# A change to a kernel

A Trainium2 kernel in Tile for eight cores. Each change is traced through the code before it is run; then its result is given, and at the end why.

## The inputs

From the reference program:

~~~python
kernel_name = 'mk_seq_preln_d1_jaxref_r8_8ba3ef'
~~~

The reference program's inputs, by name, type and shape, before any split over the cores:

~~~text
L0_attn_x: bfloat16 [4, 1024, 128]
L0_attn_Wq: bfloat16 [128, 128]
L0_attn_bq: bfloat16 [128]
L0_attn_Wk: bfloat16 [128, 128]
L0_attn_bk: bfloat16 [128]
L0_attn_Wv: bfloat16 [128, 128]
L0_attn_bv: bfloat16 [128]
L0_attn_Wo: bfloat16 [128, 128]
L0_attn_bo: bfloat16 [128]
L0_ffn_Wg: bfloat16 [128, 8]
L0_ffn_Ws1: bfloat16 [128, 256]
L0_ffn_Ws3: bfloat16 [128, 256]
L0_ffn_Ws2: bfloat16 [256, 128]
L0_ffn_We1: bfloat16 [8, 128, 256]
L0_ffn_We3: bfloat16 [8, 128, 256]
L0_ffn_We2: bfloat16 [8, 256, 128]
~~~

## The kernel

This version passes the check below.

~~~python
from contextlib import ExitStack
import ml_dtypes
import numpy as np
from concourse import bass, mybir
BF = mybir.dt.bfloat16
FH = mybir.dt.float16
F32 = mybir.dt.float32
ACT = mybir.ActivationFunctionType
ALU = mybir.AluOpType
ENG = mybir.EngineType
EPS = 1e-5
H, NS = 16, 4
SAFE = 39000.0
Y_LAG = 4
SCALE = 1.0 / float(np.sqrt(8.0))
def input_shard_spec():
    return {"L0_attn_x": (("core_a", "core_b"), None, None)}
def kernel(tc, ins, outs):
    nc = tc.nc
    out = outs[0]
    x = ins["L0_attn_x"]
    par = nc.gpsimd.partition_id() & 1
    par_pe = {}
    k = np.arange(128)[:, None]
    i = np.arange(64)[None, :]
    masks = np.stack([np.where(k <= 2 * i + p, 1.0, 0.0) for p in range(2)], 0).astype(ml_dtypes.bfloat16)
    mask_d = nc.inline_tensor(masks, name="causal_masks")
    c = np.arange(256)[None, :]
    keeps = np.stack([np.where(c <= 2 * k + p, 1.0, 0.0) for p in range(2)], 0).astype(ml_dtypes.bfloat16)
    keep_d = nc.inline_tensor(keeps, name="causal_keep")
    k_scr = nc.dram_tensor("k_scr", [128, 1024], FH)
    q_scr = nc.dram_tensor("q_scr", [128, NS * 128], FH)
    v_scr = nc.dram_tensor("v_scr", [H, 1024, 8], BF)
    hm = np.zeros((128, H, 128), np.float16)
    for h in range(H):
        hm[8 * h : 8 * h + 8, h, :] = 1.0
    hm_d = nc.inline_tensor(hm, name="head_masks")
    with ExitStack() as st:
        cp = st.enter_context(tc.sbuf_pool(name="const", bufs=1))
        wk = st.enter_context(tc.sbuf_pool(name="work", bufs=2))
        pp = st.enter_context(tc.sbuf_pool(name="probs", bufs=12))
        sm = st.enter_context(tc.sbuf_pool(name="small", bufs=4))
        psS = st.enter_context(tc.psum_pool(name="psS", bufs=3))
        psA = st.enter_context(tc.psum_pool(name="psA", bufs=1))
        tl = st.enter_context(tc.sbuf_pool(name="tail", bufs=8))
        sl = st.enter_context(tc.sbuf_pool(name="slow", bufs=1))
        x4 = st.enter_context(tc.sbuf_pool(name="x2", bufs=1))
        x_sb = cp.tile([128, 8, 128], BF, name="x_sb")
        xv = x[0].rearrange("(s p) d -> p s d", p=128)
        identt = cp.tile([128, 128], BF, name="ident")
        idht = cp.tile([128, 128], FH, name="idh")
        ident, idh = identt[:], idht[:]
        wraw = cp.tile([128, 4, 128], BF, name="wraw")
        bqk = cp.tile([128, 2], BF, name="bqk")
        hmask = cp.tile([128, H, 128], FH, name="hmask")
        bvo = cp.tile([128, 2, 128], BF, name="bvo")
        cmask = cp.tile([128, 64], BF, name="cmask")
        xq = cp.tile([128, NS, 128], BF, name="xq")
        wg = cp.tile([128, 8], BF, name="wg")
        w1 = cp.tile([128, 9, 256], BF, name="w1")
        w3 = cp.tile([128, 9, 256], BF, name="w3")
        w2 = cp.tile([128, 9, 2, 128], BF, name="w2")
        def attn_in(nm):
            return ins["L0_attn_" + nm]
        def ffn_in(nm):
            return ins["L0_ffn_" + nm]
        nc.sync.dma_start(out=x_sb[:, 0:2, :], in_=xv[:, 0:2, :])
        nc.scalar.dma_start(out=wraw[:, 0, :], in_=attn_in("Wq")[:, :])
        nc.sync.dma_start(out=wraw[:, 1, :], in_=attn_in("Wk")[:, :])
        nc.sync.dma_start(out=bqk[:, 0:1], in_=attn_in("bq")[:, None])
        nc.sync.dma_start(out=bqk[:, 1:2], in_=attn_in("bk")[:, None])
        nc.sync.dma_start(out=x_sb[:, 2:4, :], in_=xv[:, 2:4, :])
        nc.sync.dma_start(out=hmask[:, 0:8, :], in_=hm_d[:, 0:8, :])
        nc.sync.dma_start(out=hmask[:, 8:16, :], in_=hm_d[:, 8:16, :])
        nc.sync.dma_start(out=wraw[:, 2, :], in_=attn_in("Wv")[:, :])
        nc.sync.dma_start(out=bvo[:, 0, :], in_=attn_in("bv")[None, :].to_broadcast([128, 128]))
        nc.sync.dma_start(out=x_sb[:, 4:8, :], in_=xv[:, 4:8, :])
        nc.sync.dma_start(out=wraw[:, 3, :], in_=attn_in("Wo")[:, :])
        nc.sync.dma_start(out=bvo[:, 1, :], in_=attn_in("bo")[None, :].to_broadcast([128, 128]))
        nc.sync.dma_start(out=wg[:], in_=ffn_in("Wg")[:, :])
        nc.sync.dma_start(out=w1[:, 8, :], in_=ffn_in("Ws1")[:, :])
        nc.sync.dma_start(out=w3[:, 8, :], in_=ffn_in("Ws3")[:, :])
        nc.sync.dma_start(out=w2[:, 8], in_=ffn_in("Ws2").rearrange("(c f) d -> f c d", f=128))
        nc.sync.dma_start(out=w1[:, 0:8, :], in_=ffn_in("We1").rearrange("e d f -> d e f"))
        nc.sync.dma_start(out=w3[:, 0:8, :], in_=ffn_in("We3").rearrange("e d f -> d e f"))
        for c in range(2):
            nc.sync.dma_start(out=w2[:, 0:8, c, :], in_=ffn_in("We2").rearrange("e (c f) d -> c f e d", f=128)[c])
        nhalf = cp.tile([128, 8], F32, name="nhalf")
        inv_e = cp.tile([128, 8], F32, name="inv_e")
        qall = cp.tile([128, NS, 128], FH, name="qall")
        ones = cp.tile([128, 128], FH, name="ones")
        same_head = cp.tile([128, 128], FH, name="same_head")
        aslow = cp.tile([128, NS, H, 8], FH, name="aslow")
        flag = cp.tile([128, 1], mybir.dt.int32, name="flag")
        aall = cp.tile([128, NS, H, 8], FH, name="aall")
        vaug = cp.tile([128, 8, H, 9], BF, name="vaug")
        bqkf = cp.tile([128, 2], F32, name="bqkf")
        wT = cp.tile([128, 3, 128], BF, name="wT")
        woT = cp.tile([128, 128], FH, name="woT")
        epst = cp.tile([128, 1], F32, name="epst")
        xn = cp.tile([128, 8, 128], FH, name="xn")
        xT = cp.tile([128, 8, 128], FH, name="xT")
        kT = cp.tile([128, 8, 128], FH, name="kT")
        qm = [cp.tile([128, H, 128], FH, name=f"qm{j}") for j in range(NS)]
        mv = cp.tile([128, 8, 2], F32, name="mv")
        rstd = cp.tile([128, 8], F32, name="rstd")
        xb = cp.tile([128, NS, 128], F32, name="xb")
        osb = [cp.tile([128, 128], BF, name=f"osb{j}") for j in range(NS)]
        every = [cp.tile([128, 8, 128], BF, name=f"every{j}") for j in range(NS)]
        xTq = xT[:].rearrange("p s t -> p (s t)").rearrange("p (j i t) -> p j i t", j=NS, t=2)
        sched = ExitStack()
        sched.enter_context(tc.manual_schedule(engines={ENG.PE, ENG.Activation, ENG.DVE, ENG.Pool}))
        def bn(src, mvt):
            stt = sm.tile([128, 6], F32, name="bnst")
            nc.vector.bn_stats(stt[:], src)
            nc.vector.bn_aggr(mvt, stt[:])
        sts = {}
        def p_stats1(j):
            sts[j] = sm.tile([128, 2, 6], F32, name="bnst2")
            for n in range(2):
                nc.vector.bn_stats(sts[j][:, n, :], x_sb[:, 2 * j + n, :])
        def p_stats2(j):
            for n in range(2):
                nc.vector.bn_aggr(mv[:, 2 * j + n, :], sts[j][:, n, :])
        def p_stats(j):
            p_stats1(j)
            p_stats2(j)
        def p_rstd_pool(j):
            sl = slice(2 * j, 2 * j + 2)
            ve = sm.tile([128, 2], F32, name="ve")
            nc.vector.tensor_scalar_add(ve[:], mv[:, sl, 1], EPS)
            nc.gpsimd.tensor_tensor(rstd[:, sl], ve[:], nhalf[:, 0:2], ALU.pow)
        def p_xn(j, eng):
            for s in (2 * j, 2 * j + 1):
                eng.tensor_scalar(xn[:, s, :], x_sb[:, s, :], mv[:, s, 0:1], rstd[:, s : s + 1], ALU.subtract, ALU.mult)
        def p_slot():
            return psA.tile([128, 512], F32, tag="misc", name="pro")
        def p_xT_mm(j, slot=None):
            pt = (p_slot() if slot is None else slot)[:, 0:128].bitcast(FH).rearrange("p (s t) -> p s t", s=2)
            for s in (2 * j, 2 * j + 1):
                nc.tensor.transpose(pt[:, s - 2 * j, :], xn[:, s, :], idh)
            return pt
        def p_xT_cp(j, pt):
            nc.vector.tensor_copy(xT[:, 2 * j : 2 * j + 2, :], pt)
        def p_qk_mm(j, slot=None):
            pk = (p_slot() if slot is None else slot)
            nc.tensor.matmul(pk[:, 0:128], wT[:, 0, :], xTq[:, j, :, bass.ds(par_pe[0], 1)], start=True, stop=True)
            nc.tensor.matmul(pk[:, 256:512], wT[:, 1, :], xT[:, 2 * j : 2 * j + 2, :], start=True, stop=True)
            return pk
        def p_qk_cp(j, pk):
            nc.vector.tensor_scalar_add(qall[:, j, :], pk[:, 0:128], bqkf[:, 0:1])
        def p_kT(j, pk, eng):
            kp = pk[:, 256:512].rearrange("p (s t) -> p s t", s=2)
            kt = kT[:, 2 * j : 2 * j + 2, :]
            if eng is nc.scalar:
                nc.scalar.activation(kt, kp, ACT.Identity, bias=bqkf[:, 1:2])
            else:
                eng.tensor_scalar_add(kt, kp, bqkf[:, 1:2])
        def p_qm(j, eng, h0, n):
            eng.tensor_tensor(qm[j][:, h0 : h0 + n, :], qall[:, j, :].unsqueeze(1).to_broadcast([128, n, 128]), hmask[:, h0 : h0 + n, :], ALU.mult)
        def p_v_mm(j, slot=None):
            pv_ = (p_slot() if slot is None else slot)[:, 256:512].rearrange("p (s t) -> p s t", s=2)
            for s in (2 * j, 2 * j + 1):
                nc.tensor.matmul(pv_[:, s - 2 * j, :], xT[:, s, :], wT[:, 2, :], start=True, stop=True)
            return pv_
        def p_v_cp(j, pv_):
            for s in (2 * j, 2 * j + 1):
                nc.vector.tensor_tensor(
                    vaug[:, s, :, 0:8],
                    pv_[:, s - 2 * j, :].rearrange("p (h d) -> p h d", h=H),
                    bvo[:, 0, :].rearrange("p (h d) -> p h d", h=H),
                    ALU.add,
                )
        def p_wT_mm(n, slot=None):
            pw = (p_slot() if slot is None else slot)[:, 128:192].bitcast(BF)
            nc.tensor.transpose(pw, wraw[:, n, :], ident)
            return pw
        def p_wT_cp(n, pw):
            nc.vector.tensor_copy(woT[:] if n == 3 else wT[:, n, :], pw)
        units = []
        for j in range(NS):
            order = [2 * j, 2 * j + 1] + list(range(2 * j))
            for kb in order:
                if kb == 2 * j + 1:
                    units.append((j, kb, list(range(16)), 64))
                else:
                    units.append((j, kb, list(range(8)), 0))
                    units.append((j, kb, list(range(8, 16)), 0))
        n_u = len(units)
        s_tiles, p_tiles, pv_t = {}, {}, {}
        last_of = {j: max(u for u in range(n_u) if units[u][0] == j) for j in range(NS)}
        pv_left = {j: sum(len(un[2]) for un in units if un[0] == j) for j in range(NS)}
        pv_first = {j: True for j in range(NS)}
        def e_qk(u):
            j, kb, heads, c0 = units[u]
            n = len(heads)
            s = psS.tile([128, 1024], F32, tag="S", name="S")
            s_tiles[u] = s
            for g in range(2):
                hs = heads[g * n // 2 : (g + 1) * n // 2]
                nc.tensor.matmul(
                    s[:, 512 * g : 512 * (g + 1)], kT[:, kb, :], qm[j][:, hs[0] : hs[-1] + 1, c0:128], start=True, stop=True
                )
        def e_exp(u):
            j, kb, heads, c0 = units[u]
            n, w = len(heads), 128 - c0
            p = pp.tile([128, n, w], BF, tag="P", name="P")
            p_tiles[u] = p
            nc.scalar.activation(p[:], s_tiles.pop(u)[:].rearrange("p (h q) -> p h q", h=n), ACT.Exp, scale=SCALE)
            if kb >= 2 * j:
                for g in range(0, n, 8):
                    ph = p[:, g : g + 8, 0:64]
                    nc.gpsimd.tensor_tensor(ph, ph, cmask[:].unsqueeze(1).to_broadcast([128, 8, 64]), ALU.mult)
        def e_pv(u):
            j, kb, heads, c0 = units[u]
            if j not in pv_t:
                pv_t[j] = psA.tile([128, H, 9], F32, tag="pv", name="pv")
            p = p_tiles.pop(u)
            for a, h in enumerate(heads):
                pv_left[j] -= 1
                nc.tensor.matmul(
                    pv_t[j][c0:128, h, :], p[:, a, :], vaug[:, kb, h, :], start=pv_first[j], stop=pv_left[j] == 0, skip_group_check=True
                )
                pv_first[j] = False
        x1s, x2Ts, ys = {}, {}, {}
        def normalise(j):
            pv = pv_t[j]
            rl = sm.tile([128, H], F32, name="rl")
            return [
                lambda: nc.vector.reciprocal(rl[:], pv[:, :, 8]),
                lambda: nc.vector.tensor_tensor(aall[:, j], pv[:, :, 0:8], rl[:].unsqueeze(2).to_broadcast([128, H, 8]), ALU.mult),
            ]
        gates, wlast, scaled_Ts = {}, [], []
        def e_gate(key):
            gates[key][0] -= 1
            if gates[key][0]:
                return
            _, pg, ex = gates.pop(key)
            nc.scalar.activation(ex[:], pg[:, :, 0:2], ACT.Exp, scale=-1.0)
        def g_slot_post(js, tag, last):
            n, j0 = len(js), js[0]
            def bank(shape, dt, name):
                return psA.tile(shape, dt, tag=tag, name=name)
            def small(shape, name):
                return sm.tile(shape, F32, name=name + str(n))
            yield [lambda: patch(j0, n)]
            pt = bank([128, n, 128], FH, "pat")
            for i in range(n):
                nc.tensor.transpose(pt[:, i, :], aall[:, j0 + i].rearrange("p h d -> p (h d)"), idh)
            yield None
            aT = wk.tile([128, n, 128], FH, name=f"aT{n}")
            yield [lambda: nc.vector.tensor_copy(aT[:], pt[:])]
            po = bank([128, n, 128], F32, "po")
            for i in range(n):
                nc.tensor.matmul(po[:, i, :], aT[:, i, :], woT[:], start=True, stop=True)
            yield None
            x1 = x4.tile([128, n, 128], F32, name=f"x1_{n}")
            mv2 = small([128, n, 2], "mv2")
            stt = small([128, n, 6], "bnst")
            ve = small([128, n], "ve2")
            for i in range(n):
                x1s[j0 + i] = x1[:, i, :]
            yield (
                [lambda: nc.vector.tensor_tensor(x1[:], po[:], xb[:, j0 : j0 + n, :], ALU.add)]
                + [lambda i=i: nc.vector.bn_stats(stt[:, i, :], x1[:, i, :]) for i in range(n)]
                + [lambda i=i: nc.vector.bn_aggr(mv2[:, i, :], stt[:, i, :]) for i in range(n)]
                + [lambda: nc.vector.tensor_scalar_add(ve[:], mv2[:, :, 1], EPS)]
            )
            r2 = small([128, n], "r2")
            nc.gpsimd.tensor_tensor(r2[:], ve[:], nhalf[:, 0:n], ALU.pow)
            yield None
            if not last:
                yield []
                yield None
            xn2 = wk.tile([128, n, 128], FH, name=f"xn2_{n}")
            yield [
                lambda i=i: nc.vector.tensor_scalar(
                    xn2[:, i, :], x1[:, i, :], mv2[:, i, 0:1], r2[:, i : i + 1], ALU.subtract, ALU.mult
                )
                for i in range(n)
            ]
            pt2 = bank([128, n, 128], FH, "pt2")
            for i in range(n):
                nc.tensor.transpose(pt2[:, i, :], xn2[:, i, :], idh)
            yield None
            x2T = x4.tile([128, n, 9, 128], FH, name=f"x2T{n}")
            for i in range(n):
                x2Ts[j0 + i] = x2T[:, i]
            yield [lambda: nc.vector.tensor_copy(x2T[:, :, 8, :], pt2[:])]
            pg = bank([128, n, 8], F32, "pg")
            for i in range(n):
                nc.tensor.matmul(pg[:, i, :], x2T[:, i, 8, :], wg[:], start=True, stop=True)
            yield None
            ex = small([128, n, 2], "ex")
            m8 = small([128, n, 8], "m8")
            mt = small([128, n, 8], "mt")
            rest = small([128, n, 8], "rest")
            keep = small([128, n, 8], "keep")
            k0 = small([128, n, 8], "k0")
            k1 = small([128, n, 8], "k1")
            den = small([128, n], "den")
            rden = small([128, n], "rden")
            wgt = sm.tile([128, n, 8], F32 if last else FH, name=f"wgt{n}")
            lg = small([128, n, 8], "lg")
            def wide(t, c):
                return t[:, :, c : c + 1].to_broadcast([128, n, 8])
            first = [lambda: nc.vector.tensor_copy(lg[:], pg[:])]
            first += [lambda i=i: nc.vector.max(m8[:, i, :], lg[:, i, :]) for i in range(n)]
            if last:
                first.append(lambda: nc.gpsimd.tensor_tensor(ex[:, 0], inv_e[:, 0:2], m8[:, 0, 0:2], ALU.pow))
            else:
                gates[tag] = [2, m8, ex]
            first += [lambda: nc.vector.memset(mt[:, :, 2:8], 3.0e38), lambda: nc.vector.tensor_copy(mt[:, :, 0:2], m8[:, :, 0:2])]
            first += [lambda i=i: nc.vector.match_replace(rest[:, i, :], mt[:, i, :], lg[:, i, :], -3.0e38) for i in range(n)]
            first += [
                lambda: nc.vector.tensor_tensor(keep[:], lg[:], rest[:], ALU.is_gt),
                lambda: nc.vector.tensor_tensor(k0[:], lg[:], wide(m8, 0), ALU.is_equal),
                lambda: nc.vector.tensor_tensor(k0[:], k0[:], keep[:], ALU.mult),
                lambda: nc.vector.tensor_tensor(k1[:], keep[:], k0[:], ALU.subtract),
            ]
            if last:
                for i in range(0, len(first), 2):
                    yield first[i : i + 2]
                    yield None
            else:
                yield first
                yield None
            if not last:
                yield []
                yield None
            ops = [
                lambda: nc.vector.tensor_scalar(ex[:], ex[:], 1.0e37, 1.0, ALU.min, ALU.add),
                lambda: nc.vector.tensor_tensor(den[:], ex[:, :, 0], ex[:, :, 1], ALU.add),
                *([lambda: nc.vector.tensor_scalar_mul(den[:], den[:], 3.0)] if last else []),
                lambda: nc.vector.tensor_tensor(k0[:], k0[:], wide(ex, 1), ALU.mult),
                lambda: nc.vector.tensor_tensor(k1[:], k1[:], wide(ex, 0), ALU.mult),
                lambda: nc.vector.reciprocal(rden[:], den[:]),
                lambda: nc.vector.tensor_tensor(k0[:], k0[:], k1[:], ALU.add),
                lambda: nc.vector.tensor_tensor(wgt[:], k0[:], rden[:].unsqueeze(2).to_broadcast([128, n, 8]), ALU.mult),
            ]
            if last:
                wlast.append(wgt)
                for i in range(0, len(ops), 2):
                    yield ops[i : i + 2]
                    yield None
                return
            xs = [x4.tile([128, 8, 128], FH, name=f"xs{i}") for i in range(n)]
            def scaled(i, c, eng):
                es = slice(4 * c, 4 * c + 4)
                eng.tensor_tensor(
                    xs[i][:, es, :],
                    xn2[:, i, :].unsqueeze(1).to_broadcast([128, 4, 128]),
                    wgt[:, i, es].unsqueeze(2).to_broadcast([128, 4, 128]),
                    ALU.mult,
                )
            def half(i, c, pt3):
                nc.vector.tensor_copy(x2T[:, i, 4 * c : 4 * c + 4, :], pt3[:, 4 * c : 4 * c + 4, :])
            def scaled_T(i):
                if i < 2:
                    pt3 = bank([128, 8, 128], FH, "pt3")
                else:
                    pt3 = psS.tile([128, 8, 128], FH, tag="S", name="pt3")
                for e in range(8):
                    nc.tensor.transpose(pt3[:, e, :], xs[i][:, e, :], idh)
                return [lambda c=c: half(i, c, pt3) for c in range(2)]
            yield ops
            yield None
            yield [lambda c=c: scaled(0, c, nc.vector) for c in range(2)] + [
                lambda i=i, c=c: scaled(i, c, nc.gpsimd) for i in range(1, n) for c in range(2)
            ]
            scaled_Ts.extend(lambda i=i: scaled_T(i) for i in range(n))
            yield None
        def mm_h(o, j, e):
            for f in range(2):
                nc.tensor.matmul(o[:, f, :], w1[:, e, 128 * f : 128 * f + 128], x2Ts[j][:, 8, :], start=True, stop=True)
        def mm_g(o, j, e):
            for f in range(2):
                nc.tensor.matmul(o[:, f, :], w3[:, e, 128 * f : 128 * f + 128], x2Ts[j][:, 8 if j == NS - 1 else e, :], start=True, stop=True)
        pairs = [(j, 8) for j in range(NS - 2)] + [(j, e) for j in range(NS - 2) for e in range(8)]
        pairs += [(NS - 1, 8), (NS - 2, 8)] + [(j, e + n) for e in range(0, 8, 4) for j in (NS - 1, NS - 2) for n in range(4)]
        jobs = [pairs[i : i + 2] for i in range(0, len(pairs), 2)]
        j_tiles, j_silu, j_prod = {}, {}, {}
        def f_hg(k):
            s = psS.tile([128, 2, 2, 2, 128], F32, tag="S", name="hgw")
            j_tiles[k] = s
            for n, (j, e) in enumerate(jobs[k]):
                mm_h(s[:, 0, n], j, e)
            for n, (j, e) in enumerate(jobs[k]):
                mm_g(s[:, 1, n], j, e)
        def f_silu(k):
            a = tl.tile([128, 2, 2, 128], BF, tag="tsilu", name="tsilu")
            j_silu[k] = a
            nc.scalar.activation(a[:], j_tiles[k][:, 0], ACT.Silu)
        def f_prod(k):
            b = tl.tile([128, 2, 2, 128], BF, tag="tprod", name="tprod")
            j_prod[k] = b
            if k in on_pool:
                gs = tl.tile([128, 2, 2, 128], BF, tag="tgate", name="tgate")
                nc.scalar.copy(gs[:], j_tiles.pop(k)[:, 1])
                nc.gpsimd.tensor_tensor(b[:], gs[:], j_silu.pop(k)[:], ALU.mult)
            else:
                nc.vector.tensor_tensor(b[:], j_tiles.pop(k)[:, 1], j_silu.pop(k)[:], ALU.mult)
        def y_at(j, e):
            if j < NS - 1 or e == 8:
                if "all" not in y_t:
                    y_t["all"] = psA.tile([128, NS, 128], F32, tag="misc", name="yall")
                return "all", y_t["all"][:, j, :]
            if "last" not in y_t:
                y_t["last"] = psA.tile([128, 4, 128], F32, tag="pv", name="ylast")
            return e, y_t["last"][:, e % 4, :]
        def f_y(k):
            b = j_prod.pop(k)
            for n, (j, e) in enumerate(jobs[k]):
                key, dst = y_at(j, e)
                if key == "all":
                    y_left[0] -= 1
                    first, final = key not in y_open, not y_left[0]
                    y_open.add(key)
                else:
                    first = final = True
                for f in range(2):
                    nc.tensor.matmul(
                        dst, b[:, n, f, :], w2[:, e, f, :], start=first and f == 0, stop=final and f == 1, skip_group_check=True
                    )
        acc = {}
        def f_out(k):
            for j, e in jobs[k]:
                if j < NS - 1 and e == 7:
                    nc.vector.scalar_tensor_tensor(osb[j][:], y_t["all"][:, j, :], 1.0 / 3.0, x1s[j], ALU.mult, ALU.add)
                    send(j)
                elif j == NS - 1:
                    src = y_at(j, e)[1]
                    prev = x1s[j] if e == 8 else acc[0][:]
                    sc = 1.0 / 3.0 if e == 8 else wlast[0][:, 0, e : e + 1]
                    if e == 7:
                        dst = osb[j]
                    else:
                        dst = tl.tile([128, 128], F32, tag="acc", name="acc")
                    acc[0] = dst
                    nc.vector.scalar_tensor_tensor(dst[:], src, sc, prev, ALU.mult, ALU.add)
                    if e == 7:
                        send(j)
        y_t, y_open = {}, set()
        y_left = [sum(j < NS - 1 or e == 8 for j, e in pairs)]
        on_pool = {4, 6, 8, 10, 12, 14}
        def stage(name, queue):
            r = pe_phase(name, queue)
            if state[name] == "dve" and queue:
                r = pe_phase(name, queue)
            return r
        def phase2():
            while posts:
                for op in stage("posts", posts):
                    op()
                for key in list(gates):
                    e_gate(key)
            for dl, v in sorted(pend_pv):
                e_pv(v)
                if v == n_u - 2:
                    for op in scaled_Ts[0]():
                        op()
            f_hg(1)
            tail = [g_slot_post([NS - 1], "pv", True)]
            state["tail"] = "dve"
            n_j = len(jobs)
            for op in normalise(NS - 1):
                op()
            done_y = done_out = 0
            k = 0
            while done_out < n_j:
                outs_ready = done_y
                for _ in range(2):
                    if done_y < n_j and (done_y <= k - Y_LAG or k >= n_j):
                        f_y(done_y)
                        done_y += 1
                if 2 <= k < n_j:
                    f_hg(k)
                chain = []
                if k == 5:
                    chain = scaled_Ts[2]()
                chain3 = stage("tail", tail)
                if k == 0:
                    chain = scaled_Ts[1]()
                if k < n_j:
                    f_silu(k)
                while done_out < outs_ready:
                    f_out(done_out)
                    done_out += 1
                for op in chain3:
                    op()
                if k < n_j:
                    f_prod(k)
                for op in chain:
                    op()
                k += 1
        ov = out.rearrange("b (j p t) d -> j p b t d", j=NS, t=2)
        def send(j):
            inc = cc.remote_dma_broadcast_einops(every[j][:], osb[j][:], remote_sem=cc.sems[j], repeat="R p f -> S p R f")
            cc.wait_inc(cc.sems[j], inc, acquire=[every[j][:]])
            nc.sync.dma_start(out=ov[j], in_=every[j][:].rearrange("p (b t) d -> p b t d", t=2))
        cc = st.enter_context(tc.collective(replica_groups=[list(range(8))], shared_outs=[e[:] for e in every], sems=NS))
        warm = cp.tile([128, 512], FH, name="warm")
        par_pe[0] = nc.tensor.partition_id() & 1
        nc.vector.memset(warm[:], 0.0)
        nc.vector.memset(epst[:], EPS)
        nc.gpsimd.memset(ident, 1.0)
        nc.gpsimd.affine_select(ident, ident, pattern=[[-1, 128]], compare_op=ALU.is_equal, fill=0.0, base=0, channel_multiplier=1)
        nc.gpsimd.tensor_copy(idh, ident)
        nc.gpsimd.memset(nhalf[:], -0.5)
        nc.gpsimd.memset(inv_e[:], float(np.exp(-1.0)))
        nc.gpsimd.dma_start(out=cmask[:], in_=mask_d[bass.ds(par, 1), :, :].rearrange("o k i -> (o k) i"))
        nc.gpsimd.tensor_copy(bqkf[:], bqk[:])
        wps = psA.tile([128, 512], F32, tag="pv", name="wps")
        def warm_up(n, w=512):
            for _ in range(n):
                nc.tensor.matmul(wps[:, 0:w], warm[:, 0:128], warm[:, 0:w], start=True, stop=True)
        warm_up(4)
        p_stats(0)
        sd = sm.tile([128, 2], F32, name="sd")
        nc.scalar.activation(sd[:], mv[:, 0:2, 1], ACT.Sqrt, bias=epst[:])
        nc.vector.reciprocal(rstd[:, 0:2], sd[:])
        pw = psS.tile([128, 2, 128], BF, tag="S", name="pwqk")
        for n in range(2):
            nc.tensor.transpose(pw[:, n, :], wraw[:, n, :], ident)
        warm_up(7, 128)
        nc.scalar.copy(wT[:, 0:2, :], pw[:])
        nc.scalar.preload_act_table(ACT.Exp)
        p_xn(0, nc.vector)
        p_stats1(1)
        pt = p_xT_mm(0)
        warm_up(4, 128)
        p_xT_cp(0, pt)
        p_stats2(1)
        p_rstd_pool(1)
        nc.gpsimd.memset(vaug[:, :, :, 8:9], 1.0)
        nc.gpsimd.memset(ones[:], 1.0)
        nc.gpsimd.tensor_copy(same_head[:].rearrange("p (h d) -> p h d", d=8), hmask[:, :, 0:8])
        nc.gpsimd.dma_start(
            out=xq[:], in_=x[0].rearrange("(j p t) d -> p j t d", p=128, t=2)[:, :, bass.ds(par, 1), :].rearrange("p j t d -> p j (t d)")
        )
        pk = p_qk_mm(0)
        warm_up(4)
        p_qk_cp(0, pk)
        p_kT(0, pk, nc.scalar)
        p_qm(0, nc.vector, 0, 4)
        p_qm(0, nc.vector, 4, 4)
        e_qk(0)
        p_xn(1, nc.vector)
        pt = p_xT_mm(1)
        p_qm(0, nc.vector, 8, 8)
        e_qk(1)
        p_xT_cp(1, pt)
        pk1 = p_qk_mm(1)
        p_stats(2)
        p_rstd_pool(2)
        p_qk_cp(1, pk1)
        p_qm(1, nc.vector, 0, 4)
        p_qm(1, nc.vector, 4, 4)
        def slow_attention():
            gp, ve = nc.gpsimd, nc.vector
            bad = nc.values_load(flag[0:1, 0:1], engines=[ENG.Pool, ENG.DVE, ENG.SP], min_val=0, max_val=1)
            with tc.If(bad > 0):
                keep = sl.tile([128, 256], BF, name="skeep")
                gp.dma_start(out=keep[:], in_=keep_d[bass.ds(par, 1), :, :].rearrange("o k i -> (o k) i"))
                neg = sl.tile([128, 256], F32, name="sneg")
                ve.tensor_scalar(neg[:], keep[:], 9.0e15, -9.0e15, ALU.mult, ALU.add)
                nc.sync.dma_start(out=k_scr[:, :], in_=kT[:].rearrange("p s t -> p (s t)"))
                nc.sync.dma_start(out=q_scr[:, :], in_=qall[:].rearrange("p j i -> p (j i)"))
                for s in range(8):
                    nc.sync.dma_start(out=v_scr[:, 128 * s : 128 * s + 128, :].rearrange("h k d -> k h d"), in_=vaug[:, s, :, 0:8])
                for j in range(NS):
                    n = 256 * (j + 1)
                    qt = sl.tile([128, 128], FH, name="sqt")
                    nc.sync.dma_start(out=qt[:], in_=q_scr[:, 128 * j : 128 * j + 128].rearrange("d i -> i d"))
                    for h0 in range(0, H, 4):
                        sc = sl.tile([128, 4, 1024], F32, name="ssc")
                        m = sl.tile([128, 4], F32, name="sm")
                        l = sl.tile([128, 4], F32, name="sl")
                        oc = sl.tile([128, NS, 32], F32, name="soc")
                        o = sl.tile([128, 32], F32, name="so")
                        for c in range(j + 1):
                            ks = slice(256 * c, 256 * c + 256)
                            big = sl.tile([128, 32, 256], F32, name="sbig")
                            for d0 in (0, 16):
                                kb = sl.tile([128, 16, 256], FH, tag="skv", name="skb")
                                r0 = 8 * h0 + d0
                                nc.sync.dma_start(out=kb[:], in_=k_scr[r0 : r0 + 16, ks].unsqueeze(0).to_broadcast([128, 16, 256]))
                                qh = qt[:, r0 : r0 + 16].unsqueeze(2).to_broadcast([128, 16, 256])
                                gp.tensor_tensor(big[:, d0 : d0 + 16, :], kb[:], qh, ALU.mult)
                            ve.tensor_reduce(
                                sc[:, :, ks], big[:].rearrange("p (h d) k -> p h k d", d=8), mybir.AxisListType.X, ALU.add
                            )
                        gp.tensor_scalar_mul(sc[:, :, 0:n], sc[:, :, 0:n], SCALE)
                        dg = sc[:, :, n - 256 : n]
                        gp.tensor_tensor(dg, dg, keep[:].unsqueeze(1).to_broadcast([128, 4, 256]), ALU.mult)
                        gp.tensor_tensor(dg, dg, neg[:].unsqueeze(1).to_broadcast([128, 4, 256]), ALU.add)
                        ve.tensor_reduce(m[:], sc[:, :, 0:n], mybir.AxisListType.X, ALU.max)
                        mb = m[:].unsqueeze(2).to_broadcast([128, 4, n])
                        gp.tensor_tensor(sc[:, :, 0:n], mb, sc[:, :, 0:n], ALU.subtract)
                        gp.tensor_tensor(sc[:, :, 0:n], inv_e[:, 0:1].unsqueeze(2).to_broadcast([128, 4, n]), sc[:, :, 0:n], ALU.pow)
                        ve.tensor_reduce(l[:], sc[:, :, 0:n], mybir.AxisListType.X, ALU.add)
                        ve.reciprocal(l[:], l[:])
                        for c in range(j + 1):
                            ks = slice(256 * c, 256 * c + 256)
                            big = sl.tile([128, 32, 256], F32, name="sbig")
                            for i in range(4):
                                vb = sl.tile([128, 256, 8], BF, tag="skv", name="svb")
                                nc.sync.dma_start(out=vb[:], in_=v_scr[h0 + i, ks, :].unsqueeze(0).to_broadcast([128, 256, 8]))
                                gp.tensor_tensor(
                                    big[:, 8 * i : 8 * i + 8, :],
                                    vb[:].rearrange("p k d -> p d k"),
                                    sc[:, i, ks].unsqueeze(1).to_broadcast([128, 8, 256]),
                                    ALU.mult,
                                )
                            ve.tensor_reduce(oc[:, c, :], big[:], mybir.AxisListType.X, ALU.add)
                        ve.tensor_reduce(o[:], oc[:, 0 : j + 1, :].rearrange("p c x -> p x c"), mybir.AxisListType.X, ALU.add)
                        ve.tensor_tensor(
                            aslow[:, j, h0 : h0 + 4, :],
                            o[:].rearrange("p (h d) -> p h d", d=8),
                            l[:].unsqueeze(2).to_broadcast([128, 4, 8]),
                            ALU.mult,
                        )
        def patch(j0, n):
            nc.vector.copy_predicated(
                aall[:, j0 : j0 + n].rearrange("p j h d -> p (j h d)"),
                flag[:].to_broadcast([128, 128 * n]),
                aslow[:, j0 : j0 + n].rearrange("p j h d -> p (j h d)"),
            )
        def g_prologue():
            yield []
            yield None
            yield [lambda: p_qm(1, nc.vector, 8, 8), lambda: p_xn(2, nc.vector)]
            slot = p_slot()
            pt2 = p_xT_mm(2, slot)
            pw = p_wT_mm(2, slot)
            yield None
            yield [lambda: p_xT_cp(2, pt2), lambda: p_wT_cp(2, pw), lambda: p_stats1(3)]
            pk2 = p_qk_mm(2)
            yield None
            yield [lambda: p_qk_cp(2, pk2), lambda: p_kT(2, pk2, nc.vector), lambda: p_stats2(3), lambda: p_rstd_pool(3)]
            pvp0 = p_v_mm(0)
            yield None
            yield [lambda: p_v_cp(0, pvp0), lambda: p_qm(2, nc.vector, 0, 4)]
            pvp1 = p_v_mm(1)
            yield None
            yield [lambda: p_v_cp(1, pvp1), lambda: p_qm(2, nc.vector, 4, 4)]
            pw = p_wT_mm(3)
            yield None
            yield [lambda: p_wT_cp(3, pw), lambda: p_qm(2, nc.vector, 8, 8)]
            pvp2 = p_v_mm(2)
            yield None
            yield [lambda: p_v_cp(2, pvp2), lambda: p_xn(3, nc.vector)]
            yield None
            yield []
            pt3 = p_xT_mm(3)
            yield None
            yield [lambda: p_xT_cp(3, pt3)]
            pk3 = p_qk_mm(3)
            yield None
            yield [lambda: p_qk_cp(3, pk3), lambda: p_kT(3, pk3, nc.vector)]
            pvp3 = p_v_mm(3)
            yield None
            yield [lambda: p_v_cp(3, pvp3), lambda: p_qm(3, nc.vector, 0, 4)]
            yield None
            yield [lambda: p_qm(3, nc.vector, 4, 4)]
            yield None
            nc.gpsimd.tensor_tensor(xb[:], xq[:], bvo[:, 1, :].unsqueeze(1).to_broadcast([128, NS, 128]), ALU.add)
            sqk = cp.tile([128, 8, 128], FH, name="sqk")
            sqq = cp.tile([128, NS, 128], FH, name="sqq")
            nmx = cp.tile([128, 3], F32, name="nmx")
            okt = cp.tile([128, 1], FH, name="okt")
            nc.gpsimd.memset(aslow[:], 0.0)
            yield [lambda: p_qm(3, nc.vector, 8, 8), lambda: nc.vector.tensor_tensor(sqk[:], kT[:], kT[:], ALU.mult)]
            yield None
            yield [lambda: nc.vector.tensor_tensor(sqq[:], qall[:], qall[:], ALU.mult)]
            for i, rhs in enumerate((sqk[:, 0:4, :], sqk[:, 4:8, :], sqq[:])):
                nm = p_slot()
                nc.tensor.matmul(nm[:], same_head[:], rhs, start=True, stop=True)
                yield None
                yield [lambda nm=nm, i=i: nc.vector.tensor_reduce(nmx[:, i : i + 1], nm[:], mybir.AxisListType.X, ALU.max)]
            yield None
            yield [
                lambda: nc.vector.tensor_tensor(nmx[:, 0:1], nmx[:, 0:1], nmx[:, 1:2], ALU.max),
                lambda: nc.vector.tensor_tensor(nmx[:, 0:1], nmx[:, 0:1], nmx[:, 2:3], ALU.mult),
                lambda: nc.vector.tensor_scalar(okt[:], nmx[:, 0:1], SAFE, None, ALU.is_le),
            ]
            cnt = p_slot()
            nc.tensor.matmul(cnt[:, 0:1], ones[:], okt[:], start=True, stop=True)
            yield None
            yield [lambda: nc.vector.tensor_scalar(flag[:], cnt[:, 0:1], 127.5, None, ALU.is_lt)]
            yield None
        def resume(queue):
            while queue:
                r = next(queue[0], "end")
                if r != "end":
                    return r
                queue.pop(0)
            return None
        def weave(streams):
            streams = [list(x) for x in streams if x]
            while streams:
                for x in streams:
                    x.pop(0)()
                streams = [x for x in streams if x]
        pros, posts = [g_prologue()], []
        pend_pv, fin = [], []
        state = {"pros": "dve", "posts": "dve"}
        def pe_phase(name, queue):
            if state[name] == "pe" and queue:
                resume(queue)
                state[name] = "dve"
                return []
            if queue:
                r = resume(queue)
                if queue:
                    state[name] = "pe"
                return r or []
            return []
        for u in range(n_u):
            e_exp(u)
            if u == 1:
                p_kT(1, pk1, nc.scalar)
            if u == max(v for v in range(n_u) if units[v][1] == 2 * NS - 1):
                slow_attention()
            for key in list(gates):
                e_gate(key)
            if u + 2 < n_u:
                e_qk(u + 2)
            streams = [normalise(j) for j in fin]
            if NS - 2 in fin:
                posts.append(g_slot_post(list(range(NS - 1)), "misc", False))
            fin = []
            post_ops = pe_phase("posts", posts)
            if state["posts"] == "dve" and posts:
                post_ops = pe_phase("posts", posts)
            pro_ops = pe_phase("pros", pros)
            if state["pros"] == "dve" and pros:
                pro_ops = pe_phase("pros", pros)
            weave([[f for x in streams for f in x]])
            weave([pro_ops])
            weave([post_ops])
            c0 = units[u][3]
            diag = units[u][1] >= 2 * units[u][0]
            pend_pv.append((u + (5 if u < 3 else 6 + (c0 > 0) if diag else 3 if u < n_u - 6 else 2), u))
            for dl, v in sorted(pend_pv):
                if dl <= u:
                    e_pv(v)
                    pend_pv.remove((dl, v))
                    if pv_left[units[v][0]] == 0 and units[v][0] < NS - 1:
                        fin.append(units[v][0])
            if u == n_u - 2:
                f_hg(0)
        nc.scalar.preload_act_table_set("silu_and_others")
        phase2()
        sched.close()
~~~

## The check

Each version is built for the chip and then run in the instruction-level simulator with its race detector on. The run must end, and the outputs must be finite and agree with the reference within bounds. A version can fail by a data race, a semaphore race, a deadlock, NaN or inf, wrong values, a read of memory that it has not written, or a refusal by the build. The simulator fills memory that was never written with NaN and refuses most reads of bytes that still belong to an earlier tile. Tile gives a tile its slot at its first write; tiles of one tag take their slots in the order in which the code first writes them, while other ready work may be reordered; a deadlock over slots is found when the kernel is built.

## Change 1, to the kernel above

~~~diff
--- before.py
+++ after.py
@@ -678,12 +678,16 @@
                 nc.tensor.matmul(nm[:], same_head[:], rhs, start=True, stop=True)
                 yield None
                 yield [lambda nm=nm, i=i: nc.vector.tensor_reduce(nmx[:, i : i + 1], nm[:], mybir.AxisListType.X, ALU.max)]
+                yield None
+                yield []
             yield None
             yield [
                 lambda: nc.vector.tensor_tensor(nmx[:, 0:1], nmx[:, 0:1], nmx[:, 1:2], ALU.max),
                 lambda: nc.vector.tensor_tensor(nmx[:, 0:1], nmx[:, 0:1], nmx[:, 2:3], ALU.mult),
                 lambda: nc.vector.tensor_scalar(okt[:], nmx[:, 0:1], SAFE, None, ALU.is_le),
             ]
+            yield None
+            yield []
             cnt = p_slot()
             nc.tensor.matmul(cnt[:, 0:1], ones[:], okt[:], start=True, stop=True)
             yield None
~~~

### Trace

1. The diff, hunk by hunk.
 - Inside the loop over `sqk[:, 0:4, :]`, `sqk[:, 4:8, :]`, `sqq[:]`: `yield None` and `yield []` are added after each reduce into `nmx[:, i:i+1]`. This makes three extra pairs. Touched: the timing of the `misc` slots `nm` and of `nmx`.
 - After the list that writes `okt`: one more `yield None`, `yield []` before `cnt = p_slot()`. Touched: the timing of `cnt` (tag `misc`) and of `flag`.
 No shape, pool, tag, index or operand changes.

2. How the generator is driven. `state["pros"]` starts as "dve". At u=0, `pe_phase` resumes once, receives list 0 and sets "pe". At u=1 it is in "pe": it resumes up to a `None`, sets "dve", and the second call receives list 1. Every later u consumes one `None` and one list. As list and `None` alternate strictly, list k is emitted at u=k by `weave([pro_ops])`. The additions keep that alternation: reduce list, None, [], None, next list.

3. Unit numbers. For each j, `order` gives kb=2j (two units), kb=2j+1 (one) and 2j earlier blocks of two units each, so 3+4j units.
 - j=0: 0–2; j=1: 3–9; j=2: 10–20; j=3: 21–35. `n_u` is 36.
 - For j=3: kb=6 is u=21 and 22, and kb=7 is u=23. The test `units[v][1] == 2 * NS - 1` therefore selects 23, and `slow_attention()` is traced in trip u=23.

4. Lists of `g_prologue` up to the loop: 0 empty; 1 qm(1) and xn(2); 2 xT_cp(2); 3 qk_cp(2); 4 v_cp(0); 5 v_cp(1); 6 wT_cp(3); 7 v_cp(2) and xn(3); 8 empty; 9 xT_cp(3); 10 qk_cp(3); 11 v_cp(3); 12 qm(3,4,4); 13 qm(3,8,8) and `sqk`; 14 `sqq`.
 Before the change: reduces at 15, 16, 17; `okt` at 18; `flag` at 19. That is four trips before u=23.

5. After the change: reduce 0 at 15, empty 16; reduce 1 at 17, empty 18; reduce 2 at 19, empty 20; max, mult and `okt` at 21; empty 22. At u=23 the first resume emits `nc.tensor.matmul(cnt[:, 0:1], ones[:], okt[:], ...)` and the second returns the list with `nc.vector.tensor_scalar(flag[:], cnt[:, 0:1], 127.5, None, ALU.is_lt)`. That list runs in `weave([pro_ops])` of trip 23.

6. Which comes first within trip 23? The body order is `e_exp(u)`, the `slow_attention()` test, the gates, `e_qk(u + 2)`, `normalise`, the posts phase, the pros phase, then the weaves. So `nc.values_load(flag[0:1, 0:1], engines=[ENG.Pool, ENG.DVE, ENG.SP], ...)` is traced before the `cnt` matmul and before the write of `flag`.

7. Does another line write `flag` earlier? `flag = cp.tile([128, 1], mybir.dt.int32, name="flag")` only names the tile. No memset, DMA or copy names it; the other uses are the read in `values_load` and the read in `patch`. Dependencies are drawn from the accesses traced so far, so the load has no producer to wait for; the later write can at most be ordered behind it as write-after-read. `manual_schedule` includes DVE and Pool, so on DVE the load stands ahead of the `tensor_scalar` in the queue. The load thus reads bytes that nobody has written, on every schedule.

8. Could the reordering of other work save it? SP is outside the manual list, but its load is still the earlier access to `flag`, and DVE and Pool read at their fixed places as well. It cannot.

9. Remaining places: the `misc` bank. Is the prologue still using it when the posts start? Last PVs of j=2: unit 20 is due at 20+3=23, and diagonal unit 12 at 12+7=19. So `fin` holds 2 after trip 23 and `posts` is filled at u=24, whose first list is `patch`. The first bank of the posts, `pat`, is taken at u=25, after `cnt` and its reader of trip 23. The order over the single slot stays consistent, with no cycle. `patch` at u=24 also follows the write of `flag` at 23, so that reader is sound.

10. `aslow`: `nc.gpsimd.memset(aslow[:], 0.0)` is emitted in the resume that leads to list 13, still before u=23. `kT`, `qall` and `vaug` are complete by list 11. The slow branch lacks nothing except its condition.

11. Weighing. The certain fault is that the read of `flag` by `values_load` in trip 23 precedes its only write in the same trip. Whether the build notices the unwritten tile or the simulator meets the fill bytes, it is a read of memory never written. Wrong values through a branch taken on garbage would come only later. The forecast is failure as an unwritten read.

Verdict before the run: it reads memory that it has not written, or goes out of bounds (chance of passing: 3 in 100).

### Result

The version read memory that it had not written, or went out of bounds.

~~~text
concourse.bass_interp.WorkerFailure: Worker process crashed during simulation: 1 (exit code 1), 2 (exit code 1), 3 (exit code 1), 4 (exit code 1), 5 (exit code 1), 6 (exit code 1), 7 (exit code 1), 8 (exit code 1)
Worker 1 raised RuntimeError: Attempt to read data for sbuf tensor flag_163 (id: 25) accessed memory that's uninitialized
(The other workers' errors are in this exception's `raised`, and on stderr.)
~~~

## Trying a fix

Steps 5 to 7 hold the fault: flag_163 is the tile `flag`, id 25, loaded in trip 23 before its only write; all 8 workers do so. A repair must trace the load after that write yet before `patch` in trip 24; moving `slow_attention()` keeps every added pair.

~~~diff
--- before.py
+++ after.py
@@ -725,5 +725,5 @@
             if u == 1:
                 p_kT(1, pk1, nc.scalar)
-            if u == max(v for v in range(n_u) if units[v][1] == 2 * NS - 1):
+            if u == max(v for v in range(n_u) if units[v][1] == 2 * NS - 1) + 1:
                 slow_attention()
             for key in list(gates):
~~~

`flag` is written in the weave of trip 23, `values_load` follows near the start of trip 24, and `patch` comes in that trip's last weave, so both readers of `flag` and the reader of `aslow` stay behind their writers. No tile or slot is added. The remaining risk is the conditional block's new place in the manual order, but nothing queued before it needs work from behind it, so a pass is likely. Chance of passing: 93 in 100.

The patched version passed the check.

The run confirms that a load traced in trip 24, behind the write of trip 23, ends the unwritten read, on the simulator and not on a chip. The patch cures the fault and keeps every added pair. It gives up the distance between the slow branch and `patch`, now in one trip. Dropping one added pair would also put the write before trip 23.

## Why change 1 failed

The rule comes from Tile's tracking of earlier accesses: a read depends only on writes traced before it, so trace order alone decides whether the load waits. Before the change, the write at u=19 stood four trips ahead of the load, and that distance was the only protection; no line ties one to the other.

A chip would load whatever the SBUF bytes hold (not run). Stale zero with a true flag of 1 skips the slow branch, and `patch`, which sees the real flag, copies the zeros of `aslow`. A stale positive value runs the branch needlessly when the true flag is 0.

The trace in hindsight. The forecast was right, by the real cause. Steps 5 and 6 decided it, and both hold. Step 11 left open whether build or simulator would object; the message settles that it was the simulation. The first run stopped there; the patched version leaves the `flag` list in trip 23 and passed, which bears out step 9 on the order over the `misc` bank. The pass does not show that the slow branch was taken, so what step 10 says of its operands rests on the code.

To carry over. When yields are added to a generator that is stepped once per trip, recount the trip of each write that moves later and compare it, down to the order inside the trip body, with the trip where code outside the generator, such as a register load, reads that tile.
